# A change to a kernel

A Trainium2 kernel in raw Bass. Each change is traced through the code before it is run; then its result is given, and at the end why.

## The inputs

From the reference program:

~~~python
kernel_name = 'mk_xattn_ffn_d2_seqx_r4_db55a1'
~~~

The reference program's inputs, by name, type and shape:

~~~text
x: float32 [4, 1024, 256]
ctx_1024: float32 [4, 77, 256]
L0_xattn_Wg: float32 [256, 256]
L0_xattn_bg: float32 [256]
L0_xattn_Wo: float32 [256, 256]
L0_xattn_bo: float32 [256]
L0_ffn_W: float32 [8, 256, 256]
L0_ffn_b: float32 [8, 256]
L0_ffn_logits: float32 [8]
L0_ffn_u: float32 [8]
L1_xattn_Wq: float32 [256, 1024]
L1_xattn_Wk: float32 [256, 1024]
L1_xattn_Wv: float32 [256, 1024]
L1_xattn_Wo: float32 [1024, 256]
L1_ffn_w_gate: float32 [1024, 256]
L1_ffn_w_up: float32 [1024, 256]
L1_ffn_w_down: float32 [256, 1024]
~~~

## The kernel

This version passes the check below. Parts that the changes do not touch are left out, as marked.

~~~python
from contextlib import ExitStack
import concourse.bass as bass
from concourse import mybir
F32 = mybir.dt.float32
F32R = mybir.dt.float32r
BF16 = mybir.dt.bfloat16
F16 = mybir.dt.float16
U32 = mybir.dt.uint32
ALU = mybir.AluOpType
ACT = mybir.ActivationFunctionType
AX = mybir.AxisListType.X
P = 128
B, S, D = 4, 1024, 256
DC = D // P
NB = B * S // P
BPB = S // P
KEYS = 77
H, HD = 16, 64
HK = H * KEYS
NCH = -(-HK // P)
PAIRS = H // 2
BANK = 512
HEAD_GROUPS = ((0, 6), (6, 12), (12, 16))
T_GROUPS = ((0, 4), (4, 8), (8, 10))
OPS = 8
INNER = 1024
IC = INNER // P
EPS = 1e-5
MASKED = -3.0e38
MAGIC = 1.5 * 2.0 ** 23
OFFSET_16 = 1536.0
MAGIC_16 = 2.0 ** 23 + (0x6400 + OFFSET_16 - 1024)
QMAX = 127.0
CLIP = 1e-5
PADV = P - 1
def wait(eng, sem, count):
    if not (isinstance(count, int) and count <= 0):
        eng.wait_ge(sem, count)
def overlaps(j):
    return [p for p in range(PAIRS) if 2 * KEYS * p < P * (j + 1) and 2 * KEYS * (p + 1) > P * j]
def build(nc, x, cT_in, a_wg, a_bg, a_wo, a_bo, f_w, f_b, f_logits, f_u,
          b_wqT, b_wk, b_wv, b_wo, w_gateT, w_upT, w_downT, out):
    ctx = ExitStack()
    with ctx:
        def sem(name):
            return ctx.enter_context(nc.semaphore(name))
        def alloc(stack, name, shape, dt=F32):
            return stack.enter_context(nc.sbuf_tensor(name, shape, dt))
        xs = alloc(ctx, "xs", [P, NB, D])
        ident = alloc(ctx, "ident", [P, P])
        ident_h = alloc(ctx, "ident_h", [P, P], F16)
        mhalf = alloc(ctx, "mhalf", [P, 1])
        ones_b = alloc(ctx, "ones_b", [P, P], BF16)
        ones = alloc(ctx, "ones", [P, P])
        stats = alloc(ctx, "stats", [P, 2, 6])
        meanvar = alloc(ctx, "meanvar", [P, 2, 2])
        var_eps = alloc(ctx, "var_eps", [P, 2, 1])
        rstd = alloc(ctx, "rstd", [P, 2, 1])
# ... lines 59 to 68 left out
        w_inv = alloc(ctx, "w_inv", [P, 4])
        with ExitStack() as ffn:
            wq_b = {n: alloc(ffn, f"wq_{n}", [P, 2 * INNER], BF16) for n in ("g", "u", "d")}
            raw = {n: alloc(ffn, f"raw_{n}", [P, 2 * INNER]) for n in ("g", "u", "d")}
            wtmp = alloc(ffn, "wtmp", [P, 2 * INNER])
            wtmp_b = alloc(ffn, "wtmp_b", [P, 2 * INNER], BF16)
        FFN_BYTES = 3 * 2 * INNER * 2 + 3 * 2 * INNER * 4 + 2 * INNER * 6
        assert FFN_BYTES <= (B - 1) * 2 * DC * HK * 4
        ab = ExitStack()
        m_all = alloc(ab, "m_all", [P, B, 2, DC, HK], F32R)
        m_hi, m_lo = m_all[:, :, 0], m_all[:, :, 1]
        vT = alloc(ab, "vT", [P, PAIRS, B, KEYS])
        wo1 = alloc(ab, "wo1", [P, PAIRS, D])
        mask_row = alloc(ab, "mask_row", [1, B, KEYS], BF16)
        before = ExitStack()
        wv = alloc(before, "wv", [P, DC, H * HD])
        wg0 = alloc(before, "wg0", [P, DC, D])
        wo0 = alloc(before, "wo0", [P, DC, D])
        nonzero = alloc(before, "nonzero", [P, DC, B * KEYS], BF16)
        wqT = alloc(before, "wqT", [P, PAIRS, D])
        kT = alloc(before, "kT", [P, PAIRS, B * KEYS])
        bg = alloc(before, "bg", [P, DC])
        bo = alloc(before, "bo", [KEYS, D])
        gate = alloc(before, "gate", [P, DC, B * KEYS])
        cT = alloc(before, "cT", [P, DC, B * KEYS])
        before.close()
        values = ExitStack()
        pair_vT = alloc(values, "pair_vT", [P, PAIRS, 2 * KEYS + 2 * PADV])
        vwo_hi = alloc(values, "vwo_hi", [P, NCH, D], F32R)
        vwo_lo = alloc(values, "vwo_lo", [P, NCH, D], F32R)
# ... lines 99 to 110 left out
        uni = alloc(pa, "uni", [1, OPS])
        pick = alloc(pa, "pick", [1, 8, OPS])
        picked = alloc(pa, "picked", [1, OPS], U32)
        wsel = alloc(pa, "wsel", [P, DC, D])
        wsel_hi = alloc(pa, "wsel_hi", [P, DC, D], F32R)
        wsel_lo = alloc(pa, "wsel_lo", [P, DC, D], F32R)
        bsel = alloc(pa, "bsel", [P, D])
        with ExitStack() as key_weights:
            wk = alloc(key_weights, "wk", [P, DC, H * HD])
        stats2 = alloc(pa, "stats2", [P, 2, 6])
        meanvar2 = alloc(pa, "meanvar2", [P, 2, 2])
        var_eps2 = alloc(pa, "var_eps2", [P, 2, 1])
        rstd2 = alloc(pa, "rstd2", [P, 2, 1])
        shift2 = alloc(pa, "shift2", [P, 2, 1])
        xn2 = alloc(pa, "xn2", [P, 2, D])
        x2T_hi = alloc(pa, "x2T_hi", [P, 2, DC, P], F32R)
        x2T_lo = alloc(pa, "x2T_lo", [P, 2, DC, P], F32R)
        nmax0 = alloc(pa, "nmax0", [P, 2, 1])
        den0 = alloc(pa, "den0", [P, 2, 1])
# ... lines 130 to 159 left out
        hmax = alloc(ctx, "hmax", [P, 2, 1])
        c2 = alloc(ctx, "c2", [P, 2, 1])
        r2 = alloc(ctx, "r2", [P, 2, 1])
        s_h = alloc(ctx, "s_h", [P, 2, 2])
        s_y = alloc(ctx, "s_y", [P, 4, 1])
        hq_f = alloc(ctx, "hq_f", [P, 2, INNER])
        hqT = alloc(ctx, "hqT", [P, 2, IC, P], BF16)
        y = alloc(ctx, "y", [P, 2, D])
        bank = [ctx.enter_context(nc.psum_tensor(f"bank{i}", [P, BANK], F32)) for i in range(8)]
        ld_c, ld_a, ld_pick, ld_k, ld_q, ld_v, ld_wo, ld_sel, ld_ffn = (
            sem(n) for n in ("ld_c", "ld_a", "ld_pick", "ld_k", "ld_q", "ld_v", "ld_wo", "ld_sel", "ld_ffn"))
        st_out = [sem("st_even"), sem("st_odd")]
        ld_x = [sem(f"ld_x{b}") for b in range(B)]
        consts, dve_seq, picked_ok, pick_ln, pick_z = (sem(n) for n in ("consts", "dve_seq", "picked_ok", "pick_ln", "pick_z"))
        nz_ok, cnt_ok, mask_ok, k_gate, cwo_ok = (sem(n) for n in ("nz_ok", "cnt_ok", "mask_ok", "k_gate", "cwo_ok"))
        prep_mm, prep_hi, prep_lo, sel_hi = (sem(n) for n in ("prep_mm", "prep_hi", "prep_lo", "sel_hi"))
        phase = sem("phase")
        a_stats, a_mv, a_eps, a_rstd, a_xn, a_T, a_Thi, a_Tlo, a_sc, a_nmax, a_exp, a_eT, a_eThi, a_eTlo, a_rden, a_pv = (
            sem("a_" + n) for n in ("stats", "mv", "eps", "rstd", "xn", "T", "Thi", "Tlo", "sc", "nmax", "exp", "eT",
                                    "eThi", "eTlo", "rden", "pv"))
# ... lines 180 to 195 left out
        c_gu = sem("c_gu")
        def pipeline(eng, step, depth, lead=0, first=0, last=NB):
            start = first + depth + 2
            count = (last - lead - start) // 2 * 2
            for t in range(first - lead, start):
                step(t, t % 2, lambda k, t=t: first <= t - k < last)
            with eng.Fori(0, count // 2) as i:
                t = i * 2 + start
                step(t, start % 2, lambda k: True)
                step(t + 1, (start + 1) % 2, lambda k: True)
            for t in range(start + count, last + depth):
                step(t, t % 2, lambda k, t=t: first <= t - k < last)
        def stage_b(eng, step, at_batch, batches=range(1, B)):
            def two_steps(t):
                step(t, 1, lambda k: True)
                step(t + 1, 0, lambda k: True)
# ... lines 212 to 225 left out
        def slot4(t, k):
            return slots4[(id4[0] - k) % 4]
        slots4, id4 = [0, 1, 2, 3], [0]
        def pipeline4(eng, step, depth, last=NB):
# ... lines 230 to 241 left out
        def wait_apart(eng, *needs):
            counts = [(sem_, n if isinstance(n, int) else eng.compute_val(n)) for sem_, n in needs]
            eng.wait_ge(consts, 4)
            for sem_, n in counts:
                wait(eng, sem_, n)
        FIRST_VALUES = {-1: range(0, 2), 0: range(2, 4), 1: range(4, 6), 2: range(6, 8), 3: range(8, NCH)}
        T_SUM = (B - 1) * BPB + 8
        def batch_of(g):
            return g // BPB
        def block(tile, g):
            return tile[:, bass.ds(g, 1), :].rearrange("p o d -> p (o d)")
        N_GATE, N_CWO, N_K, N_V, N_M = DC, B, PAIRS, PAIRS, DC * H
        FIRST_CWO = N_GATE
        FIRST_K = FIRST_CWO + N_CWO
        FIRST_V = FIRST_K + N_K
        FIRST_M = FIRST_V + N_V
        N_PREP = FIRST_M + N_M
        def low_parts(n):
            return min(n, FIRST_K) + min(max(n - FIRST_M, 0), N_M)
        PREP_BANKS = 7
        blk = ctx.enter_context(nc.Block())
        @blk.sync
        def _(sp):
            sp.dma_start(cT[:, :, :], cT_in.rearrange("(c p) n -> p c n", p=P)).then_inc(ld_c, 16)
            sp.dma_start(wg0[:, :, :], a_wg.rearrange("(c p) n -> p c n", p=P)).then_inc(ld_a, 16)
            with nc.allow_non_contiguous_dma(reason="256 biases, once"):
                sp.dma_start(bg[:, :], a_bg.rearrange("(c p) -> p c", p=P)).then_inc(ld_a, 16)
            sp.dma_start(wo0[:, :, :], a_wo.rearrange("(c p) n -> p c n", p=P)).then_inc(ld_a, 16)
            sp.dma_start(bo[:, :], a_bo.rearrange("(o n) -> o n", o=1).broadcast_to([KEYS, D])).then_inc(ld_a, 16)
            sp.dma_start(logit[:, :], f_logits.rearrange("(o n) -> o n", o=1)).then_inc(ld_pick, 16)
            sp.dma_start(uni[:, :], f_u.rearrange("(o n) -> o n", o=1)).then_inc(ld_pick, 16)
            sp.dma_start(wk[:, :, :], b_wk.rearrange("(c p) n -> p c n", p=P)).then_inc(ld_k, 16)
            sp.dma_start(wv[:, :, :], b_wv.rearrange("(c p) n -> p c n", p=P)).then_inc(ld_v, 16)
            sp.dma_start(wqT[:, :, :], b_wqT.rearrange("(c p) n -> p c n", p=P)).then_inc(ld_q, 16)
            xb = x.rearrange("b (g p) d -> b p g d", p=P)
            sp.dma_start(xs[:, 0:BPB, :], xb[0]).then_inc(ld_x[0], 16)
            sp.dma_start(wo1[:, :, :], b_wo.rearrange("(c p) n -> p c n", p=P)).then_inc(ld_wo, 16)
            for b in range(1, B):
                sp.dma_start(xs[:, b * BPB:(b + 1) * BPB, :], xb[b]).then_inc(ld_x[b], 16)
            sp.wait_ge(picked_ok, 1)
            op = sp.value_load(picked[0:1, 0:1], min_val=0, max_val=OPS - 1)
            sp.dma_start(wsel[:, :, :], f_w[bass.ds(op, 1), :, :].rearrange("o (c p) n -> p (o c) n", p=P)).then_inc(ld_sel, 16)
            sp.dma_start(bsel[:, :], f_b[bass.ds(op, 1), :].broadcast_to([P, D])).then_inc(ld_sel, 16)
            sp.wait_ge(b_sc, 3 * (B - 1) * BPB)
            for n, src in (("g", w_gateT), ("u", w_upT), ("d", w_downT)):
                sp.dma_start(raw[n][:, :].rearrange("p (c n) -> p c n", n=src.shape[1]),
                             src.rearrange("(c p) n -> p c n", p=P)).then_inc(ld_ffn, 16)
            outb = out.rearrange("b (g p) d -> (b g) p d", p=P)
            with sp.Fori(0, NB // 2) as i:
                for q in range(2):
                    sp.wait_ge(c_y, i * 2 + q + 1)
                    sp.dma_start(outb[bass.ds(i * 2 + q, 1), :, :].rearrange("o p d -> (o p) d"), y[:, q, :]).then_inc(st_out[q], 16)
            for q in range(2):
                sp.wait_ge(st_out[q], 16 * (NB // 2))
        @blk.gpsimd
        def _(pool):
# ... lines 298 to 307 left out
            def inverse_root(ready, mv, ve, rs, eps_done, done, free, g, par):
                wait_apart(pool, (ready, g + 1), *([(free, g - 1)] if free else []))
                gp.tensor_scalar(ve[:, par, :], mv[:, par, 1:2], EPS, 1.0, ALU.add, ALU.mult).then_inc(eps_done, 1)
                pool.wait_ge(eps_done, g + 1)
                gp.tensor_tensor(rs[:, par, :], ve[:, par, :], mhalf[:, :], ALU.pow).then_inc(done, 1)
            def norm_shift(mv, rs, sh, rstd_done, free, done, g, par):
                wait_apart(pool, (rstd_done, g + 1), (free, g - 1))
                gp.tensor_scalar(sh[:, par, :], mv[:, par, 0:1], rs[:, par, :], -1.0, ALU.mult, ALU.mult).then_inc(done, 1)
            pool.wait_ge(prep_mm, FIRST_M)
            gp.memset(pair_vT[:, :, :], 0.0).then_inc(v_zero, 1)
            def step_a(t, par, live):
                if live(7):
                    g = t - 7
                    pool.wait_ge(f_xn, g + 1)
                    if isinstance(g, int) and g == 0:
                        pool.wait_ge(ld_sel, 32)
                    gp.tensor_tensor(block(xs, g), block(xs, g), bsel[:, :], ALU.add).then_inc(f_bias, 1)
                if live(5):
                    inverse_root(f_mv, meanvar2, var_eps2, rstd2, f_eps, f_rstd, f_xn, t - 5, (par + 1) % 2)
# ... lines 327 to 335 left out
            def pair_values(b):
                for half in range(2):
                    rows = slice(half * HD, (half + 1) * HD)
                    at = PADV + half * KEYS
                    gp.tensor_copy(pair_vT[rows, :, at:at + KEYS],
                                   vT[rows, :, bass.ds(b, 1), :].rearrange("p c o k -> p c (o k)")).then_inc(v_pair, 1)
                    wait_apart(pool, (v_pair, 2 * b + half + 1))
            def step_b(t, par, live):
# ... lines 344 to 360 left out
            def step_c(t, par, live):
                if live(3):
                    g, q = t - 3, (par + 1) % 2
                    up = s_up[:, slot4(t, 3), :]
                    wait_apart(pool, (c_r2, g + 1), (c_hqf, g - 1))
                    gp.tensor_scalar(s_h[:, q, 0:1], r2[:, q, :], up, QMAX, ALU.mult, ALU.mult).then_inc(c_sh, 1)
                    wait_apart(pool, (c_sh, g + 1), (c_hT, g - 1))
                    gp.tensor_scalar(hq_f[:, q, :], h[:, q, :], s_h[:, q, 0:1], MAGIC_16, ALU.mult, ALU.add).then_inc(c_hqf, 1)
            pipeline4(pool, step_c, 6)
        @blk.tensor
        def _(pe):
            mm = nc.tensor.matmul
            def split_mm(o, a_hi, a_lo, c_hi, c_lo, start, stop):
                mm(o, a_hi, c_hi, start=start, stop=False)
                mm(o, a_hi, c_lo, start=False, stop=False)
                return mm(o, a_lo, c_hi, start=False, stop=stop)
# ... lines 377 to 381 left out
            n = 0
            def free_bank():
                if n >= PREP_BANKS:
                    pe.wait_ge(prep_hi, n - PREP_BANKS + 1)
                    pe.wait_ge(prep_lo, low_parts(n - PREP_BANKS + 1))
                return bank[n % PREP_BANKS]
            pe.wait_ge(ld_c, 16)
            pe.wait_ge(ld_a, 64)
            for eo in range(DC):
                o = free_bank()[:, 0:B * KEYS]
                for c in range(DC):
                    last = mm(o, wg0[:, c, eo * P:(eo + 1) * P], cT[:, c, :], start=c == 0, stop=c == DC - 1)
                last.then_inc(prep_mm, 1)
                n += 1
            for b in range(B):
                o = free_bank()[0:KEYS, 0:D]
                for c in range(DC):
                    last = mm(o, cT[:, c, b * KEYS:(b + 1) * KEYS], wo0[:, c, :], start=c == 0, stop=c == DC - 1)
                last.then_inc(prep_mm, 1)
                n += 1
            def project_context(w):
                nonlocal n
                for p in range(PAIRS):
                    o = free_bank()[:, 0:B * KEYS]
                    for c in range(DC):
                        last = mm(o, w[:, c, p * P:(p + 1) * P], cT[:, c, :], start=c == 0, stop=c == DC - 1)
                    last.then_inc(prep_mm, 1)
                    n += 1
            pe.wait_ge(ld_k, 16)
            project_context(wk)
            pe.wait_ge(ld_v, 16)
            project_context(wv)
            pe.wait_ge(ld_q, 16)
            for hh in range(H):
                rows = slice(HD * (hh % 2), HD * (hh % 2) + HD)
                pe.wait_ge(prep_hi, FIRST_K + hh // 2 + 1)
                for io in range(DC):
                    mm(free_bank()[:, 0:B * KEYS], wqT[rows, hh // 2, io * P:(io + 1) * P], kT[rows, hh // 2, :],
                       start=True, stop=True).then_inc(prep_mm, 1)
                    n += 1
            def value_out(b, chunks=range(NCH), banks=(4, 5, 6)):
                pe.wait_ge(v_pair, 2 * b + 2)
                for j in chunks:
                    if j < 3:
                        wait(pe, b_pTlo, 3 * BPB * b)
                        wait(pe, b_pThi, 3 * BPB * b)
                    else:
                        pe.wait_ge(vw_hi, NCH * b + j - 2)
                        pe.wait_ge(vw_lo, NCH * b + j - 2)
                    ps = overlaps(j)
                    for p in ps:
                        at = P * j - 2 * KEYS * p + PADV
                        last = mm(bank[banks[j % 3]][:, 0:D], pair_vT[:, p, at:at + P], wo1[:, p, :],
                                  start=p == ps[0], stop=p == ps[-1])
                    last.then_inc(vw_mm, 1)
                if NCH - 1 in chunks:
                    wait_apart(pe, (vw_hi, NCH * (b + 1)), (vw_lo, NCH * (b + 1)))
            pe.wait_ge(prep_hi, N_PREP)
            pe.wait_ge(prep_lo, low_parts(N_PREP))
            pe.wait_ge(consts, 6)
            T1, SC, ET, PV, T2, FF = (bank[0], bank[6]), bank[1], bank[2], bank[3], (bank[4], bank[7]), bank[5]
            COPIES = 3
            def step_a(t, par, live):
# ... lines 445 to 483 left out
                if live(4):
# ... lines 485 to 488 left out
                    split_mm(PV[:, 0:D], e0T_hi[:, q, :], e0T_lo[:, q, :],
                             cwo_hi[:, bass.ds(b, 1), :].rearrange("p o d -> p (o d)"),
                             cwo_lo[:, bass.ds(b, 1), :].rearrange("p o d -> p (o d)"), True, True).then_inc(a_pv, 1)
                if isinstance(t, int) and t in FIRST_VALUES:
                    value_out(0, FIRST_VALUES[t], (4, 5, 7))
# ... lines 494 to 496 left out
            XT, SCB, PT, OB = bank[0], bank[1:4], bank[4:7], bank[7]
            def scores(g, q, b, i):
                h0, h1 = HEAD_GROUPS[i]
                w = (h1 - h0) * KEYS
                wait_apart(pe, (b_exp, 3 * g - 2 + i))
                mrow = mask_row[0:1, bass.ds(b, 1), :].broadcast_to([1, h1 - h0, KEYS])
                mm(SCB[i][:, 0:w], ones_b[0:1, :], mrow, start=True, stop=False)
                for c in range(DC):
                    ms = [m[:, bass.ds(b, 1), c, h0 * KEYS:h1 * KEYS].rearrange("p o d -> p (o d)") for m in (m_hi, m_lo)]
                    last = split_mm(SCB[i][:, 0:w], xT_hi[:, q, c, :], xT_lo[:, q, c, :], ms[0], ms[1], False, c == DC - 1)
                last.then_inc(b_sc, 1)
            def step_b(t, par, live):
# ... lines 509 to 511 left out
                if live(3):
# ... lines 513 to 516 left out
                    for i, (j0, j1) in enumerate(T_GROUPS):
                        pe.wait_ge(b_norm, 3 * g + min(i + 2, 3))
                        for j in range(j0, j1):
                            last = nc.tensor.transpose(PT[i][:, (j - j0) * P:(j - j0 + 1) * P],
# ... lines 521 to 544 left out
            XQ, GU, HT, YB = bank[0], bank[1:5], [bank[i][:, :].bitcast(F16) for i in (5, 6)], bank[7]
# ... lines 546 to 577 left out
                    pe.wait_ge(c_hqT, g + 1)
                    wait(pe, c_y, g)
                    for j in range(IC):
                        last = mm(YB[:, 0:D], hqT[:, q, j, :], wd[:, j, :], start=j == 0, stop=j == IC - 1)
                    last.then_inc(c_dn, 1)
            pipeline4(pe, step_c, 6)
        @blk.scalar
        def _(act):
            sc = nc.scalar
            act.wait_ge(ld_pick, 32)
            sc.activation(pick[:, 0, :], uni[:, :], ACT.Ln).then_inc(pick_ln, 1)
            act.wait_ge(pick_ln, 1)
            sc.activation(pick[:, 1, :], pick[:, 0, :], ACT.Ln, scale=-1.0).then_inc(pick_ln, 1)
            act.wait_ge(pick_z, 1)
            sc.activation(pick[:, 3, :], pick[:, 2, :], ACT.Exp, accum_out=pick[:, 4, 0:1]).then_inc(pick_ln, 1)
            act.wait_ge(pick_ln, 3)
            sc.activation(pick[:, 4, 1:2], pick[:, 4, 0:1], ACT.Ln).then_inc(pick_ln, 1)
            def hi_part(n, o, src, **kw):
                act.wait_ge(prep_mm, n + 1)
                return sc.activation(o, src, ACT.Copy, **kw)
            n = 0
            act.wait_ge(ld_a, 64)
            for eo in range(DC):
                act.wait_ge(prep_mm, n + 1)
                sc.activation(gate[:, eo, :], bank[n % PREP_BANKS][:, 0:B * KEYS], ACT.Identity,
                              bias=bg[:, eo:eo + 1]).then_inc(prep_hi, 1)
                n += 1
            for eo in range(DC):
                act.wait_ge(prep_hi, eo + 1)
                sc.activation(gate_hi[:, :, eo, 0:KEYS], gate[:, eo, :].rearrange("p (b k) -> p b k", b=B),
                              ACT.Copy).then_inc(k_gate, 1)
            for b in range(B):
                act.wait_ge(cwo_ok, b + 1)
                sc.activation(cwo_hi[:, b, :], cwo[:, :], ACT.Copy).then_inc(prep_hi, 1)
                n += 1
            for p in range(PAIRS):
                hi_part(n, kT[:, p, :], bank[n % PREP_BANKS][:, 0:B * KEYS]).then_inc(prep_hi, 1)
                n += 1
            for p in range(PAIRS):
                hi_part(n, vT[:, p, :, :].rearrange("p b k -> p (b k)"), bank[n % PREP_BANKS][:, 0:B * KEYS]).then_inc(prep_hi, 1)
                n += 1
            for hh in range(H):
                if hh == 4:
                    act.wait_ge(ld_sel, 32)
                    sc.activation(wsel_hi[:, :, :], wsel[:, :, :], ACT.Copy).then_inc(sel_hi, 1)
                    act.wait_ge(v_zero, 1)
                    act.wait_ge(prep_hi, FIRST_M)
                    for half in range(2):
                        rows, at = slice(half * HD, (half + 1) * HD), PADV + half * KEYS
                        sc.activation(pair_vT[rows, :, at:at + KEYS], vT[rows, :, 0, :], ACT.Copy).then_inc(v_pair, 1)
                for io in range(DC):
                    hi_part(n, m_hi[:, :, io, hh * KEYS:(hh + 1) * KEYS],
                            bank[n % PREP_BANKS][:, 0:B * KEYS].rearrange("p (b k) -> p b k", b=B),
                            scale=HD ** -0.5).then_inc(prep_hi, 1)
                    n += 1
            def take_hi(T_sem, bank_, dst, done, free, g, q, w):
                act.wait_ge(T_sem, g + 1)
                if free is not None:
                    wait(act, free, g - 1)
                sc.activation(dst[:, q, :, :].rearrange("p c n -> p (c n)"), bank_[:, 0:w], ACT.Copy).then_inc(done, 1)
            def normed(src, rs, sh, dst, ready, free, done, g, q):
                act.wait_ge(ready, g + 1)
                wait(act, free, g - 1)
                sc.activation(dst[:, q, :], src, ACT.Identity, scale=rs[:, q, :], bias=sh[:, q, :]).then_inc(done, 1)
            def value_hi(b, chunks=range(NCH), banks=(4, 5, 6)):
                for j in chunks:
                    act.wait_ge(vw_mm, NCH * b + j + 1)
                    if j == 0:
                        wait(act, b_pv, BPB * b)
                    sc.activation(vwo_hi[:, j, :], bank[banks[j % 3]][:, 0:D], ACT.Copy).then_inc(vw_hi, 1)
            def step_a(t, par, live):
                if live(7):
# ... lines 650 to 663 left out
                if live(3):
                    g, q = t - 3, (par + 1) % 2
                    act.wait_ge(a_eT, g + 1)
                    wait(act, a_pv, g - 1)
                    sc.activation(e0T_hi[:, q, :], bank[2][0:KEYS, 0:P], ACT.Copy).then_inc(a_eThi, 1)
                if isinstance(t, int) and t in FIRST_VALUES:
                    value_hi(0, FIRST_VALUES[t], (4, 5, 7))
# ... lines 671 to 673 left out
            def exp_group(g, q, i):
                h0, h1 = HEAD_GROUPS[i]
                act.wait_ge(b_nmax, 3 * g + i + 1)
                for hh in range(h0, h1):
                    last = sc.activation(e[:, q, hh * KEYS:(hh + 1) * KEYS], bank[1 + i][:, (hh - h0) * KEYS:(hh - h0 + 1) * KEYS],
                                         ACT.Exp, bias=nmax[:, q, hh:hh + 1], accum_out=den[:, q, hh:hh + 1])
                last.then_inc(b_exp, 1)
            def step_b(t, par, live):
                if live(5):
                    normed(block(xs, t - 5), rstd3, shift3, xn3, n_shift, n_amax, n_xn, t - 5, (par + 1) % 2)
                if live(3):
                    g = t - 3
                    wait(act, b_pv, g)
                    for i, (j0, j1) in enumerate(T_GROUPS):
                        act.wait_ge(b_pT, 3 * g + i + 1)
                        sc.activation(pT_hi[:, j0:j1, :].rearrange("p c n -> p (c n)"), bank[4 + i][:, 0:(j1 - j0) * P],
                                      ACT.Copy).then_inc(b_pThi, 1)
                if live(2):
                    wait(act, b_pT, 3 * (t - 3))
# ... lines 693 to 702 left out
            def step_c(t, par, live):
# ... lines 704 to 716 left out
                if live(4):
# ... lines 718 to 720 left out
                    sc.activation(hqT[:, q, :, :].rearrange("p c n -> p (c n)"), bank[5 + q][:, :].bitcast(F16),
                                  ACT.Copy, bias=-OFFSET_16).then_inc(c_hqT, 1)
                if live(0):
                    g, q = t, par
# ... lines 725 to 730 left out
                if live(3):
                    g, q = t - 3, (par + 1) % 2
                    act.wait_ge(c_c2, g + 1)
                    wait(act, c_y, g - 3)
                    sc.activation(s_y[:, slot4(t, 3), :], c2[:, q, :], ACT.Copy, scale=w_mean[:, 3:4]).then_inc(c_sy, 1)
            pipeline4(act, step_c, 6)
        @blk.vector
        def _(dve):
            v = nc.vector
            seq = [0]
            def chain(ins):
                seq[0] += 1
                ins.then_inc(dve_seq, 1)
                dve.wait_ge(dve_seq, seq[0])
            dve.wait_ge(ld_c, 16)
            v.tensor_scalar(nonzero[:, :, :], cT[:, :, :], 0.0, None, ALU.not_equal).then_inc(nz_ok, 1)
            v.memset(gate_hi[:, :, :, KEYS:KEYS + 1].bitcast(F32), 0.0)
            v.memset(gate_lo[:, :, :, KEYS:KEYS + 1].bitcast(F32), 0.0)
            dve.wait_ge(ld_pick, 32)
            chain(v.tensor_reduce(pick[:, 5, 0:1], logit[:, :], axis=AX, op=ALU.max))
            v.tensor_scalar(pick[:, 2, :], logit[:, :], pick[:, 5, 0:1], None, ALU.subtract).then_inc(pick_z, 1)
            dve.wait_ge(pick_ln, 4)
            chain(v.tensor_scalar(pick[:, 6, :], pick[:, 2, :], pick[:, 4, 1:2], None, ALU.subtract))
            chain(v.tensor_tensor(pick[:, 6, :], pick[:, 6, :], pick[:, 1, :], ALU.subtract))
            chain(v.max(pick[:, 7, :], pick[:, 6, :]))
            v.max_index(picked[:, :], pick[:, 7, :], pick[:, 6, :]).then_inc(picked_ok, 1)
            dve.wait_ge(cnt_ok, 1)
            v.tensor_scalar(mask_row[:, :, :].rearrange("p b k -> p (b k)"), bank[7][0:1, 0:B * KEYS], 0.0, MASKED,
                            ALU.is_equal, ALU.mult).then_inc(mask_ok, 1)
            n = 0
            for eo in range(DC):
                dve.wait_ge(k_gate, eo + 1)
                v.tensor_tensor(gate_lo[:, :, eo, 0:KEYS], gate[:, eo, :].rearrange("p (b k) -> p b k", b=B),
                                gate_hi[:, :, eo, 0:KEYS].bitcast(F32), ALU.subtract).then_inc(prep_lo, 1)
                n += 1
            dve.wait_ge(ld_a, 64)
            for b in range(B):
                dve.wait_ge(prep_mm, n + 1)
                v.tensor_tensor(cwo[:, :], bank[n % PREP_BANKS][0:KEYS, 0:D], bo[:, :], ALU.add).then_inc(cwo_ok, 1)
                dve.wait_ge(cwo_ok, b + 1)
                dve.wait_ge(prep_hi, n + 1)
                v.tensor_tensor(cwo_lo[:, b, :], cwo[:, :], cwo_hi[:, b, :].bitcast(F32), ALU.subtract).then_inc(prep_lo, 1)
                dve.wait_ge(prep_lo, n + 1)
                n += 1
            n += 2 * PAIRS
            for hh in range(H):
                for io in range(DC):
                    dve.wait_ge(prep_hi, n + 1)
                    v.scalar_tensor_tensor(out=m_lo[:, :, io, hh * KEYS:(hh + 1) * KEYS],
                                           in0=bank[n % PREP_BANKS][:, 0:B * KEYS].rearrange("p (b k) -> p b k", b=B),
                                           scalar=HD ** -0.5, in1=m_hi[:, :, io, hh * KEYS:(hh + 1) * KEYS].bitcast(F32),
                                           op0=ALU.mult, op1=ALU.subtract).then_inc(prep_lo, 1)
                    n += 1
            dve.wait_ge(sel_hi, 1)
            v.tensor_tensor(wsel_lo[:, :, :], wsel[:, :, :], wsel_hi[:, :, :].bitcast(F32), ALU.subtract).then_inc(sel_hi, 1)
            def normed(dst, src, mv, rs, rstd_sem, T_sem, done, g, q):
                dve.wait_ge(rstd_sem, g + 1)
                wait(dve, T_sem, g - 1)
                return v.tensor_scalar(dst[:, q, :], src, mv[:, q, 0:1], rs[:, q, :], ALU.subtract, ALU.mult).then_inc(done, 1)
            def take_lo(hi_sem, bank_, hi, lo, done, g, q):
                dve.wait_ge(hi_sem, g + 1)
                v.tensor_tensor(lo[:, q, :, :].rearrange("p c n -> p (c n)"), bank_[:, 0:D],
                                hi[:, q, :, :].rearrange("p c n -> p (c n)").bitcast(F32), ALU.subtract).then_inc(done, 1)
            def value_lo(b, chunks=range(NCH), banks=(4, 5, 6)):
                for j in chunks:
                    if j == 0:
                        wait(dve, b_pv, BPB * b)
                    dve.wait_ge(vw_hi, NCH * b + j + 1)
                    v.tensor_tensor(vwo_lo[:, j, :], bank[banks[j % 3]][:, 0:D], vwo_hi[:, j, :].bitcast(F32),
                                    ALU.subtract).then_inc(vw_lo, 1)
            def step_a(t, par, live):
                if live(3):
                    g, q = t - 3, (par + 1) % 2
                    dve.wait_ge(a_sc, g + 1)
                    wait(dve, a_exp, g - 1)
                    v.tensor_reduce(nmax0[:, q, :], bank[1][:, 0:KEYS], axis=AX, op=ALU.max, negate=True).then_inc(a_nmax, 1)
                if live(4):
                    g, q = t - 4, par
                    dve.wait_ge(a_eThi, g + 1)
                    wait(dve, a_pv, g - 1)
                    v.tensor_tensor(e0T_lo[:, q, :], bank[2][0:KEYS, 0:P], e0T_hi[:, q, :].bitcast(F32),
                                    ALU.subtract).then_inc(a_eTlo, 1)
                if live(9):
                    g = t - 9
                    dve.wait_ge(f_mm, g + 1)
                    dve.wait_ge(f_bias, g + 1)
                    v.tensor_tensor(block(xs, g), bank[5][:, 0:D], block(xs, g), ALU.add).then_inc(f_x2, 1)
                if live(8):
                    g, q = t - 8, par
# ... lines 820 to 828 left out
                    g, q = t - 2, par
                    wait(dve, a_sc, g - 1)
                    take_lo(a_Thi, bank[(0, 6)[q]], xT_hi, xT_lo, a_Tlo, g, q)
                if live(5):
                    g, q = t - 5, (par + 1) % 2
                    wait_apart(dve, (f_x1, g + 1))
                    v.bn_stats(stats2[:, q, :], block(xs, g)).then_inc(f_stats, 1)
                if live(-1):
                    g, q = t + 1, (par + 1) % 2
                    if isinstance(g, int) and g in (0, BPB):
                        for b in (0,) if g == 0 else range(1, B):
                            dve.wait_ge(ld_x[b], 16)
                    v.bn_stats(stats[:, q, :], block(xs, g)).then_inc(a_stats, 1)
                if live(5):
                    g, q = t - 5, (par + 1) % 2
                    wait_apart(dve, (f_stats, g + 1), (f_shift, g - 1))
                    v.bn_aggr(meanvar2[:, q, :], stats2[:, q, :]).then_inc(f_mv, 1)
                if live(-1):
                    g, q = t + 1, (par + 1) % 2
                    wait_apart(dve, (a_stats, g + 1), (a_shift, g - 1))
# ... lines 849 to 860 left out
            def weights(t):
                i = t - (T_SUM - 3)
                if 0 <= i < 3:
                    if i == 0:
                        dve.wait_ge(ld_ffn, 48)
                    v.tensor_reduce(abs_sum[:, i:i + 1], raw[names[i]][:, :], axis=AX, op=ALU.add, apply_absolute_value=True)
                    if i == 2:
                        v.memset(abs_sum[:, 3:4], 1.0).then_inc(w_abs, 1)
                i = t - (T_SUM + 1)
                if 0 <= i < 3:
# ... lines 871 to 876 left out
                    chain(v.tensor_scalar(wtmp_b[:, :], wtmp[:, :], MAGIC, 1.0, ALU.subtract, ALU.min))
                    v.tensor_scalar(wq_b[names[i]][:, :], wtmp_b[:, :], -1.0, None, ALU.max).then_inc(w_ready, 1)
            def head_max(g, q, i):
                h0, h1 = HEAD_GROUPS[i]
                dve.wait_ge(b_sc, 3 * g + i + 1)
                v.tensor_reduce(nmax[:, q, h0:h1], bank[1 + i][:, 0:(h1 - h0) * KEYS].rearrange("p (h k) -> p h k", k=KEYS),
                                axis=AX, op=ALU.max, negate=True).then_inc(b_nmax, 1)
            def head_reciprocal(g, q, i):
                h0, h1 = HEAD_GROUPS[i]
                dve.wait_ge(b_exp, 3 * g + i + 1)
                v.reciprocal(rden[:, q, h0:h1], den[:, q, h0:h1]).then_inc(b_rden, 1)
            def step_b(t, par, live):
                g2, q2 = t - 2, par
                if live(5):
                    g, q = t - 5, (par + 1) % 2
                    dve.wait_ge(n_xn, g + 1)
                    v.tensor_reduce(amax[:, q, :], xn3[:, q, :], axis=AX, op=ALU.max, apply_absolute_value=True).then_inc(n_amax, 1)
                if live(2):
                    wait(dve, b_exp, 3 * (g2 - 1))
                    head_max(g2, q2, 0)
                if live(5):
                    g, q = t - 5, (par + 1) % 2
                    dve.wait_ge(n_amax, g + 1)
                    v.tensor_scalar(c1_all[:, bass.ds(g, 1)], amax[:, q, :], 1.0 / QMAX, CLIP / QMAX, ALU.mult, ALU.max).then_inc(n_c1, 1)
                if live(3):
                    g = t - 3
                    wait(dve, b_pv, g)
                    for i, (j0, j1) in enumerate(T_GROUPS):
                        dve.wait_ge(b_pThi, 3 * g + i + 1)
                        v.tensor_tensor(pT_lo[:, j0:j1, :].rearrange("p c n -> p (c n)"), bank[4 + i][:, 0:(j1 - j0) * P],
                                        pT_hi[:, j0:j1, :].rearrange("p c n -> p (c n)").bitcast(F32),
                                        ALU.subtract).then_inc(b_pTlo, 1)
                if live(5):
                    g, q = t - 5, (par + 1) % 2
                    wait_apart(dve, (n_c1, g + 1))
                    v.reciprocal(r1[:, q, :], c1_all[:, bass.ds(g, 1)]).then_inc(n_r1, 1)
                if live(0):
                    v.bn_stats(stats[:, par, :], block(xs, t)).then_inc(b_stats, 1)
                if live(4):
                    wait_apart(dve, (b_x3, t - 3))
                    v.bn_stats(stats3[:, par, :], block(xs, t - 4)).then_inc(n_stats, 1)
                if live(2):
                    head_max(g2, q2, 1)
# ... lines 920 to 945 left out
                if live(3):
                    g = t - 3
                    dve.wait_ge(b_pv, g + 1)
                    v.tensor_tensor(block(xs, g), bank[7][:, 0:D], block(xs, g), ALU.add).then_inc(b_x3, 1)
                if isinstance(t, int):
                    weights(t)
# ... lines 952 to 954 left out
            def step_c(t, par, live):
                if live(3):
# ... lines 957 to 960 left out
                    wait(dve, c_sy, g - 1)
                    v.tensor_scalar(c2[:, q, :], hmax[:, q, :], s_up[:, slot4(t, 3), :], CLIP, ALU.mult, ALU.max).then_inc(c_c2, 1)
                if live(1):
                    g, q = t - 1, (par + 1) % 2
                    dve.wait_ge(c_T, g + 1)
                    wait(dve, c_gu, 4 * (g - 1))
                    v.tensor_scalar(qT[:, q, :, :].rearrange("p c n -> p (c n)"), bank[0][:, 0:D], MAGIC, MAGIC,
                                    ALU.add, ALU.subtract).then_inc(c_qT, 1)
                if live(3):
                    g, q = t - 3, (par + 1) % 2
# ... lines 971 to 980 left out
                if live(2):
                    g, q = t - 2, par
                    wait(dve, c_hqf, g - 1)
                    for half in range(2):
                        cols = slice(half * BANK, (half + 1) * BANK)
                        dve.wait_ge(c_gu, 4 * g + 2 * half + 2)
                        dve.wait_ge(c_silu, 2 * g + half + 1)
                        v.tensor_tensor(h[:, q, cols], bank[2 + 2 * half][:, :], silu[:, q, cols], ALU.mult).then_inc(c_h, 1)
                    dve.wait_ge(c_h, 2 * g + 2)
                    v.tensor_reduce(hmax[:, q, :], h[:, q, :], axis=AX, op=ALU.max, apply_absolute_value=True).then_inc(c_hmax, 1)
            pipeline4(dve, step_c, 6)
def kernel(**inputs):
# ... lines 993 to 995 left out
    def arr(name):
        return np.asarray(inputs[name])
    def head_major(w):
        return w.reshape(D, HD, H).transpose(0, 2, 1).reshape(D, H * HD)
# ... lines 1000 to 1010 left out
    aps = [nc.dram_tensor(n, a.shape, F32, kind="ExternalInput").ap() for n, a in arrays.items()]
    out = nc.dram_tensor("out_0", (B, S, D), F32, kind="ExternalOutput").ap()
# ... lines 1013 to 1015 left out
~~~

## The check

Each version is built for the chip and then run in the instruction-level simulator with its race detector on. The run must end, and the outputs must be finite and agree with the reference within bounds. A version can fail by a data race, a semaphore race, a deadlock, NaN or inf, wrong values, a read of memory that it has not written, or a refusal by the build. The simulator fills memory that was never written with NaN and refuses most reads of bytes that still belong to an earlier tile.

## Change 1, to the kernel above

~~~diff
--- before.py
+++ after.py
@@ -46,6 +46,12 @@
             return ctx.enter_context(nc.semaphore(name))
         def alloc(stack, name, shape, dt=F32):
             return stack.enter_context(nc.sbuf_tensor(name, shape, dt))
+        with ExitStack() as early:
+            alloc(early, "x_first", [P, BPB, D])
+            cT_hi = alloc(early, "cT_hi", [P, DC, B * KEYS], F32R)
+            cT_lo = alloc(early, "cT_lo", [P, DC, B * KEYS], F32R)
+            wqT_hi = alloc(early, "wqT_hi", [P, PAIRS, D], F32R)
+            kT_hi = alloc(early, "kT_hi", [P, PAIRS, B * KEYS], F32R)
         xs = alloc(ctx, "xs", [P, NB, D])
         ident = alloc(ctx, "ident", [P, P])
         ident_h = alloc(ctx, "ident_h", [P, P], F16)
@@ -75,18 +81,25 @@
         FFN_BYTES = 3 * 2 * INNER * 2 + 3 * 2 * INNER * 4 + 2 * INNER * 6
         assert FFN_BYTES <= (B - 1) * 2 * DC * HK * 4
         ab = ExitStack()
+        with ExitStack() as early:
+            wk_hi = alloc(early, "wk_hi", [P, DC, H * HD], F32R)
+            wv_hi = alloc(early, "wv_hi", [P, DC, H * HD], F32R)
         m_all = alloc(ab, "m_all", [P, B, 2, DC, HK], F32R)
         m_hi, m_lo = m_all[:, :, 0], m_all[:, :, 1]
         vT = alloc(ab, "vT", [P, PAIRS, B, KEYS])
         wo1 = alloc(ab, "wo1", [P, PAIRS, D])
         mask_row = alloc(ab, "mask_row", [1, B, KEYS], BF16)
         before = ExitStack()
-        wv = alloc(before, "wv", [P, DC, H * HD])
+        with ExitStack() as whole:
+            wv = alloc(whole, "wv", [P, DC, H * HD])
+        wv_lo = alloc(before, "wv_lo", [P, DC, H * HD], F32R)
         wg0 = alloc(before, "wg0", [P, DC, D])
         wo0 = alloc(before, "wo0", [P, DC, D])
         nonzero = alloc(before, "nonzero", [P, DC, B * KEYS], BF16)
-        wqT = alloc(before, "wqT", [P, PAIRS, D])
-        kT = alloc(before, "kT", [P, PAIRS, B * KEYS])
+        with ExitStack() as whole:
+            wqT = alloc(whole, "wqT", [P, PAIRS, D])
+        wqT_lo = alloc(before, "wqT_lo", [P, PAIRS, D], F32R)
+        kT_lo = alloc(before, "kT_lo", [P, PAIRS, B * KEYS], F32R)
         bg = alloc(before, "bg", [P, DC])
         bo = alloc(before, "bo", [KEYS, D])
         gate = alloc(before, "gate", [P, DC, B * KEYS])
@@ -117,6 +130,8 @@
         bsel = alloc(pa, "bsel", [P, D])
         with ExitStack() as key_weights:
             wk = alloc(key_weights, "wk", [P, DC, H * HD])
+        with ExitStack() as key_weights:
+            wk_lo = alloc(key_weights, "wk_lo", [P, DC, H * HD], F32R)
         stats2 = alloc(pa, "stats2", [P, 2, 6])
         meanvar2 = alloc(pa, "meanvar2", [P, 2, 2])
         var_eps2 = alloc(pa, "var_eps2", [P, 2, 1])
@@ -166,8 +181,8 @@
         hqT = alloc(ctx, "hqT", [P, 2, IC, P], BF16)
         y = alloc(ctx, "y", [P, 2, D])
         bank = [ctx.enter_context(nc.psum_tensor(f"bank{i}", [P, BANK], F32)) for i in range(8)]
-        ld_c, ld_a, ld_pick, ld_k, ld_q, ld_v, ld_wo, ld_sel, ld_ffn = (
-            sem(n) for n in ("ld_c", "ld_a", "ld_pick", "ld_k", "ld_q", "ld_v", "ld_wo", "ld_sel", "ld_ffn"))
+        split_hi, split_lo, ld_c, ld_a, ld_pick, ld_k, ld_q, ld_v, ld_wo, ld_sel, ld_ffn = (
+            sem(n) for n in ("split_hi", "split_lo", "ld_c", "ld_a", "ld_pick", "ld_k", "ld_q", "ld_v", "ld_wo", "ld_sel", "ld_ffn"))
         st_out = [sem("st_even"), sem("st_odd")]
         ld_x = [sem(f"ld_x{b}") for b in range(B)]
         consts, dve_seq, picked_ok, pick_ln, pick_z = (sem(n) for n in ("consts", "dve_seq", "picked_ok", "pick_ln", "pick_z"))
@@ -257,7 +272,15 @@
         FIRST_M = FIRST_V + N_V
         N_PREP = FIRST_M + N_M
         def low_parts(n):
-            return min(n, FIRST_K) + min(max(n - FIRST_M, 0), N_M)
+            return min(n, FIRST_V) + min(max(n - FIRST_M, 0), N_M)
+        HALF_W, HALF_P = H * HD // 2, PAIRS // 2
+        SPLITS = [(cT_hi[:, :, :], cT_lo[:, :, :], cT[:, :, :], ld_c)]
+        SPLITS += [(hi_[:, :, i * HALF_W:(i + 1) * HALF_W], lo_[:, :, i * HALF_W:(i + 1) * HALF_W],
+                    w[:, :, i * HALF_W:(i + 1) * HALF_W], ld)
+                   for hi_, lo_, w, ld in ((wk_hi, wk_lo, wk, ld_k), (wv_hi, wv_lo, wv, ld_v)) for i in range(2)]
+        SPLITS += [(wqT_hi[:, i * HALF_P:(i + 1) * HALF_P, :], wqT_lo[:, i * HALF_P:(i + 1) * HALF_P, :],
+                    wqT[:, i * HALF_P:(i + 1) * HALF_P, :], ld_q) for i in range(2)]
+        OF_K, OF_V, OF_Q = 1, 3, 5
         PREP_BANKS = 7
         blk = ctx.enter_context(nc.Block())
         @blk.sync
@@ -276,12 +299,13 @@
             xb = x.rearrange("b (g p) d -> b p g d", p=P)
             sp.dma_start(xs[:, 0:BPB, :], xb[0]).then_inc(ld_x[0], 16)
             sp.dma_start(wo1[:, :, :], b_wo.rearrange("(c p) n -> p c n", p=P)).then_inc(ld_wo, 16)
-            for b in range(1, B):
-                sp.dma_start(xs[:, b * BPB:(b + 1) * BPB, :], xb[b]).then_inc(ld_x[b], 16)
             sp.wait_ge(picked_ok, 1)
             op = sp.value_load(picked[0:1, 0:1], min_val=0, max_val=OPS - 1)
             sp.dma_start(wsel[:, :, :], f_w[bass.ds(op, 1), :, :].rearrange("o (c p) n -> p (o c) n", p=P)).then_inc(ld_sel, 16)
             sp.dma_start(bsel[:, :], f_b[bass.ds(op, 1), :].broadcast_to([P, D])).then_inc(ld_sel, 16)
+            sp.wait_ge(prep_mm, N_PREP)
+            for b in range(1, B):
+                sp.dma_start(xs[:, b * BPB:(b + 1) * BPB, :], xb[b]).then_inc(ld_x[b], 16)
             sp.wait_ge(b_sc, 3 * (B - 1) * BPB)
             for n, src in (("g", w_gateT), ("u", w_upT), ("d", w_downT)):
                 sp.dma_start(raw[n][:, :].rearrange("p (c n) -> p c n", n=src.shape[1]),
@@ -399,25 +423,28 @@
                     last = mm(o, cT[:, c, b * KEYS:(b + 1) * KEYS], wo0[:, c, :], start=c == 0, stop=c == DC - 1)
                 last.then_inc(prep_mm, 1)
                 n += 1
-            def project_context(w):
+            def project_context(hi_, lo_, first):
                 nonlocal n
                 for p in range(PAIRS):
+                    if p % HALF_P == 0:
+                        pe.wait_ge(split_lo, first + p // HALF_P + 1)
                     o = free_bank()[:, 0:B * KEYS]
                     for c in range(DC):
-                        last = mm(o, w[:, c, p * P:(p + 1) * P], cT[:, c, :], start=c == 0, stop=c == DC - 1)
+                        cols = slice(p * P, (p + 1) * P)
+                        last = split_mm(o, hi_[:, c, cols], lo_[:, c, cols], cT_hi[:, c, :], cT_lo[:, c, :], c == 0, c == DC - 1)
                     last.then_inc(prep_mm, 1)
                     n += 1
-            pe.wait_ge(ld_k, 16)
-            project_context(wk)
-            pe.wait_ge(ld_v, 16)
-            project_context(wv)
-            pe.wait_ge(ld_q, 16)
+            project_context(wk_hi, wk_lo, OF_K)
+            project_context(wv_hi, wv_lo, OF_V)
             for hh in range(H):
                 rows = slice(HD * (hh % 2), HD * (hh % 2) + HD)
                 pe.wait_ge(prep_hi, FIRST_K + hh // 2 + 1)
+                pe.wait_ge(prep_lo, FIRST_K + hh // 2 + 1)
+                pe.wait_ge(split_lo, OF_Q + hh // 2 // HALF_P + 1)
                 for io in range(DC):
-                    mm(free_bank()[:, 0:B * KEYS], wqT[rows, hh // 2, io * P:(io + 1) * P], kT[rows, hh // 2, :],
-                       start=True, stop=True).then_inc(prep_mm, 1)
+                    cols = slice(io * P, (io + 1) * P)
+                    split_mm(free_bank()[:, 0:B * KEYS], wqT_hi[rows, hh // 2, cols], wqT_lo[rows, hh // 2, cols],
+                             kT_hi[rows, hh // 2, :], kT_lo[rows, hh // 2, :], True, True).then_inc(prep_mm, 1)
                     n += 1
             def value_out(b, chunks=range(NCH), banks=(4, 5, 6)):
                 pe.wait_ge(v_pair, 2 * b + 2)
@@ -595,6 +622,11 @@
             def hi_part(n, o, src, **kw):
                 act.wait_ge(prep_mm, n + 1)
                 return sc.activation(o, src, ACT.Copy, **kw)
+            def split_high(first, last):
+                for i in range(first, last):
+                    act.wait_ge(SPLITS[i][3], 16)
+                    sc.activation(SPLITS[i][0], SPLITS[i][2], ACT.Copy).then_inc(split_hi, 1)
+            split_high(0, OF_K)
             n = 0
             act.wait_ge(ld_a, 64)
             for eo in range(DC):
@@ -606,14 +638,19 @@
                 act.wait_ge(prep_hi, eo + 1)
                 sc.activation(gate_hi[:, :, eo, 0:KEYS], gate[:, eo, :].rearrange("p (b k) -> p b k", b=B),
                               ACT.Copy).then_inc(k_gate, 1)
+            split_high(OF_K, OF_V)
             for b in range(B):
                 act.wait_ge(cwo_ok, b + 1)
                 sc.activation(cwo_hi[:, b, :], cwo[:, :], ACT.Copy).then_inc(prep_hi, 1)
                 n += 1
             for p in range(PAIRS):
-                hi_part(n, kT[:, p, :], bank[n % PREP_BANKS][:, 0:B * KEYS]).then_inc(prep_hi, 1)
+                if p == 1:
+                    split_high(OF_V, OF_Q)
+                hi_part(n, kT_hi[:, p, :], bank[n % PREP_BANKS][:, 0:B * KEYS]).then_inc(prep_hi, 1)
                 n += 1
             for p in range(PAIRS):
+                if p == 1:
+                    split_high(OF_Q, len(SPLITS))
                 hi_part(n, vT[:, p, :, :].rearrange("p b k -> p (b k)"), bank[n % PREP_BANKS][:, 0:B * KEYS]).then_inc(prep_hi, 1)
                 n += 1
             for hh in range(H):
@@ -744,6 +781,11 @@
                 dve.wait_ge(dve_seq, seq[0])
             dve.wait_ge(ld_c, 16)
             v.tensor_scalar(nonzero[:, :, :], cT[:, :, :], 0.0, None, ALU.not_equal).then_inc(nz_ok, 1)
+            def split_low(first, last):
+                for i in range(first, last):
+                    dve.wait_ge(split_hi, i + 1)
+                    v.tensor_tensor(SPLITS[i][1], SPLITS[i][2], SPLITS[i][0].bitcast(F32), ALU.subtract).then_inc(split_lo, 1)
+            split_low(0, OF_K)
             v.memset(gate_hi[:, :, :, KEYS:KEYS + 1].bitcast(F32), 0.0)
             v.memset(gate_lo[:, :, :, KEYS:KEYS + 1].bitcast(F32), 0.0)
             dve.wait_ge(ld_pick, 32)
@@ -764,6 +806,7 @@
                                 gate_hi[:, :, eo, 0:KEYS].bitcast(F32), ALU.subtract).then_inc(prep_lo, 1)
                 n += 1
             dve.wait_ge(ld_a, 64)
+            split_low(OF_K, OF_V)
             for b in range(B):
                 dve.wait_ge(prep_mm, n + 1)
                 v.tensor_tensor(cwo[:, :], bank[n % PREP_BANKS][0:KEYS, 0:D], bo[:, :], ALU.add).then_inc(cwo_ok, 1)
@@ -772,7 +815,15 @@
                 v.tensor_tensor(cwo_lo[:, b, :], cwo[:, :], cwo_hi[:, b, :].bitcast(F32), ALU.subtract).then_inc(prep_lo, 1)
                 dve.wait_ge(prep_lo, n + 1)
                 n += 1
-            n += 2 * PAIRS
+            for p in range(PAIRS):
+                if p == 1:
+                    split_low(OF_V, OF_Q)
+                dve.wait_ge(prep_hi, n + 1)
+                v.tensor_tensor(kT_lo[:, p, :], bank[n % PREP_BANKS][:, 0:B * KEYS], kT_hi[:, p, :].bitcast(F32),
+                                ALU.subtract).then_inc(prep_lo, 1)
+                n += 1
+            split_low(OF_Q, len(SPLITS))
+            n += PAIRS
             for hh in range(H):
                 for io in range(DC):
                     dve.wait_ge(prep_hi, n + 1)
@@ -835,8 +886,8 @@
                     v.bn_stats(stats2[:, q, :], block(xs, g)).then_inc(f_stats, 1)
                 if live(-1):
                     g, q = t + 1, (par + 1) % 2
-                    if isinstance(g, int) and g in (0, BPB):
-                        for b in (0,) if g == 0 else range(1, B):
+                    if isinstance(g, int) and g in (0, BPB, BPB + 3):
+                        for b in {0: (0,), BPB: (1,), BPB + 3: range(2, B)}[g]:
                             dve.wait_ge(ld_x[b], 16)
                     v.bn_stats(stats[:, q, :], block(xs, g)).then_inc(a_stats, 1)
                 if live(5):
~~~

### Trace

1. The hunks in order.
 - Early stack under `xs`: `x_first`, `cT_hi`, `cT_lo`, `wqT_hi`, `kT_hi`.
 - Early stack under `m_all`: `wk_hi`, `wv_hi`.
 - `wv_lo`, `wqT_lo`, `wk_lo` take the places of `wv`, `wqT`, `wk`; `kT_lo` replaces `kT`.
 - New semaphores `split_hi`, `split_lo`.
 - `low_parts` counts up to `FIRST_V`; the `SPLITS` table has seven entries with `OF_K, OF_V, OF_Q = 1, 3, 5`.
 - Sync queue: loads of `xs` batches 1 to 3 move behind `prep_mm >= N_PREP`.
 - Tensor queue: K, V and M products become `split_mm`, with waits on `split_lo` and `prep_lo`.
 - Scalar queue: `split_high` at four places; `kT_hi` written.
 - Vector queue: `split_low` at four places; a loop writes `kT_lo`.
 - Vector `step_a`: `ld_x` waits at g = 0, 8, 11.

2. Overlay under `xs`. Bytes per partition: `x_first` 8·256·4 = 8192; `cT_hi` and `cT_lo` 2·308·4 = 2464 each; `wqT_hi` 8192; `kT_hi` 8·308·4 = 9856. The sum is 31168, below the 32768 of `xs`. Does the batch 0 load hit a split tile? It fills bytes 0 to 8191, exactly `x_first`. Batches 1 to 3 cover the rest and now follow `sp.wait_ge(prep_mm, N_PREP)`. By then every PE read is complete, and the PE waits on `split_lo` and `prep_lo` put the scalar and vector accesses before those reads. No overlap in time remains.

3. Overlay under `m_all`. `wk_hi` and `wv_hi` occupy bytes 0 to 16383 of batch 0, which spans 2·2·1232·4 = 19712 bytes. The first `m_hi` write needs `prep_mm >= 23`, and that product follows all K and V products on the PE. The Trainium skill's TensorE page says matmuls start and complete in program order, so their reads of these tiles are over.

4. In-place low parts. `wv_lo`, `wqT_lo`, `wk_lo` have the bytes and shapes of the whole weights. `v.tensor_tensor(SPLITS[i][1], SPLITS[i][2], ...)` reads and writes the same element positions in fp32, so input and output coincide exactly. The scalar read of the whole weight came earlier, closed by `dve.wait_ge(split_hi, i + 1)`. `cT_lo` is separate from `cT`, which the gate and cwo products still read.

5. Counts for prep. Indices: gate 0–1, cwo 2–5, K 6–13, V 14–21, M 22–53. Low parts are 2 + 4 + 8 = 14 = `FIRST_V`, then 32, so `low_parts(54)` = 46. Vector `n` runs 6 to 14 in the new loop, then `n += PAIRS` gives 22 = `FIRST_M`. For hh = 0 PE asks `prep_lo >= 7`, the first `kT_lo`; for hh = 15 it asks 14, the last. `free_bank` at n = 13 asks `prep_hi >= 7` and `prep_lo >= 7`, so bank 6 is released only after both readers. These agree.

6. Split counts. PE asks `split_lo` 2 and 3 for K, 4 and 5 for V, 6 and 7 for Q. `SPLITS` has one entry for cT and two each for wk, wv, wqT: total 7. The numbers are reachable if the queues progress, so the order on each queue comes next.

7. Scalar queue from its start: `act.wait_ge(ld_pick, 32)`, Ln, `act.wait_ge(pick_ln, 1)`, Ln, then `act.wait_ge(pick_z, 1)`, Exp, `act.wait_ge(pick_ln, 3)`, Ln. Only afterwards come the definitions of `hi_part` and `split_high` and the call `split_high(0, OF_K)`. Defining a function issues nothing, so the first increment of `split_hi` stands behind `act.wait_ge(pick_z, 1)`.

8. Vector queue from its start: `dve.wait_ge(ld_c, 16)`, the `nonzero` operation, then `split_low(0, OF_K)`. Its one trip, i = 0, issues `dve.wait_ge(split_hi, 1)`. The two memsets, `dve.wait_ge(ld_pick, 32)`, the max reduction, and `v.tensor_scalar(pick[:, 2, :], ...).then_inc(pick_z, 1)` all follow.

9. Can either side move first? `split_hi` starts at 0 and every printed increment of it is in the scalar `split_high`. `pick_z` starts at 0 and its printed increment is the vector instruction of step 8. A wait blocks the later instructions of its own queue; the skill's PSUM page calls the scalar and vector queues strict FIFO. So vector waits for `split_hi` = 1, held behind scalar's wait for `pick_z` = 1, held behind vector's wait. The cycle closes, with no dependence on timing or data. In the old code vector reached the `pick_z` increment after only `ld_c`, `ld_pick` and its own chain.

10. Could an unseen line release it? Part of `kernel` and of the gpsimd and PE bodies is left out. The gpsimd gap could in principle touch `pick_z`, but `pick[:, 2, :]` is produced by the vector line that carries the increment, and the scalar Exp reads that tile. Another increment before it would undo the guard's purpose. `split_hi` is a new name, and the diff shows all its uses.

11. Remaining places. The `wsel` load moves ahead of the `xs` loads and still follows `picked_ok`, so scalar's `ld_sel` wait at hh = 4 does not depend on the delayed loads. In `step_a`, live(9) suggests depth 9, so `start` = 11 and unrolled t ends at 10, making g = 11 the last integer value; the pipeline call is left out. Batch 2 begins at g = 16, after that wait. The f32r low parts are written by VectorE in SBUF, and 308 columns fit one bank. None of these adds a fault.

12. Weighing: space, overlays, counts and bank release all hold on the printed lines. The circular wait between vector's `split_hi` and scalar's `pick_z` is met within the first few instructions, on every schedule, before any prep result can be wrong. The forecast is a deadlock.

Verdict before the run: it deadlocks (chance of passing: 3 in 100).

### Result

The version deadlocked.

~~~text
DeadlockException: Deadlock detected!
simulate(): machine quiescent with 35 timeline(s) still parked — deadlock:
  core 0 I-1057: parked on SemWait { wait: SyncWait { sync_type: semaphore, id: 101, ant_name: Some("split_lo"), wait_mode: sem_ge_imm, wait_value: Some(2), wait_reg: None }, receive_overhead_ns: 29 }
  core 0 I-132: parked on SemWait { wait: SyncWait { sync_type: semaphore, id: 127, ant_name: Some("prep_mm"), wait_mode: sem_ge_imm, wait_value: Some(22), wait_reg: None }, receive_overhead_ns: 35 }
  core 0 I-4187: parked on SemWait { wait: SyncWait { sync_type: semaphore, id: 121, ant_name: Some("pick_z"), wait_mode: sem_ge_imm, wait_value: Some(1), wait_reg: None }, receive_overhead_ns: 8 }
[cut]
~~~

## Trying a fix

Step 9 found it: the scalar queue is parked on `pick_z` 1. The tensor queue's `split_lo` 2 and Pool's `prep_mm` 22 (`FIRST_M`) lie downstream; the cut list shows no vector wait. The repair must put `split_low(0, OF_K)` behind the `pick_z` increment; after `picked_ok` suffices.

~~~diff
--- before.py
+++ after.py
@@ -786,5 +786,4 @@
                     dve.wait_ge(split_hi, i + 1)
                     v.tensor_tensor(SPLITS[i][1], SPLITS[i][2], SPLITS[i][0].bitcast(F32), ALU.subtract).then_inc(split_lo, 1)
-            split_low(0, OF_K)
             v.memset(gate_hi[:, :, :, KEYS:KEYS + 1].bitcast(F32), 0.0)
             v.memset(gate_lo[:, :, :, KEYS:KEYS + 1].bitcast(F32), 0.0)
@@ -797,4 +796,5 @@
             chain(v.max(pick[:, 7, :], pick[:, 6, :]))
             v.max_index(picked[:, :], pick[:, 7, :], pick[:, 6, :]).then_inc(picked_ok, 1)
+            split_low(0, OF_K)
             dve.wait_ge(cnt_ok, 1)
             v.tensor_scalar(mask_row[:, :, :].rearrange("p b k -> p (b k)"), bank[7][0:1, 0:B * KEYS], 0.0, MASKED,
~~~

Vector now increments `pick_z` first, so scalar reaches `split_high(0, OF_K)` and vector's wait for `split_hi` 1 can be met. The increment order of `split_lo` is unchanged, so 2 to 7 keep their meaning, and no space total changes. The later split calls follow the same order on both queues. The remaining risk is a fault the deadlock hid, likely in an overlay beside a left-out tile or in the delayed `xs` loads. Chance of passing: 83 in 100.

The patched version passed the check.

The patch cures the deadlock under the check, but the patched version was not run on a chip. The cause's "must put" is false: calling `split_high(0, OF_K)`, with its definition, before `act.wait_ge(ld_pick, 32)` also breaks the cycle. Given up is splitting `cT_lo` before the pick sequence. Standing behind `picked_ok` is more than needed; right after the `pick_z` increment suffices.

## Why change 1 failed

The deciding rule is the one that step 9 uses: a queue parked on a wait issues nothing after it. Before the change, no vector wait in front of the `pick_z` increment depended on a scalar instruction, so the handover ran one way there. The Trainium skill's page on debugging hangs lists unsatisfiable semaphore waits as a cause of hangs, so a chip would hang too (not run).

The trace in hindsight. The forecast was right, and for the right cause. Steps 7 to 9 decided it, by setting the scalar order beside the vector order from the first instruction; they hold. Step 10 left the unseen gpsimd lines open; the parked scalar wait shows that nothing there released it. Step 11 took the depth 9 from `live(9)`, since the pipeline call is left out. The patched version keeps the overlays and counts of steps 2 to 6 and passed, so the check accepts them; the deadlocked run did not reach most of them.

To carry over. When a new producer and consumer pair is added to two engine queues, list the waits in front of each new instruction on both queues, and check that the producer does not stand behind a wait whose count needs, directly or through other queues, an increment that follows the new consumer wait.
